# A change to a kernel

A Trainium2 kernel in raw Bass. Each change is traced through the code before it is run; then its result is given, and at the end why.

## The inputs

From the reference program:

~~~python
kernel_name = 'mk_gnn_resnorm_d2_gnn_r32_f093d8'
~~~

The reference program's inputs, by name, type and shape:

~~~text
x: float32 [50000, 128]
src: int32 [75000]
dst: int32 [75000]
L0_gnn_Wl0: float32 [128, 128]
L0_gnn_Wr0: float32 [128, 128]
L0_gnn_att0: float32 [128]
L0_gnn_b0: float32 [128]
L0_gnn_Wl1: float32 [128, 128]
L0_gnn_Wr1: float32 [128, 128]
L0_gnn_att1: float32 [128]
L0_gnn_b1: float32 [128]
L0_gnn_Wl2: float32 [128, 128]
L0_gnn_Wr2: float32 [128, 128]
L0_gnn_att2: float32 [128]
L0_gnn_b2: float32 [128]
L1_gnn_W1: float32 [128, 128]
L1_gnn_b1: float32 [128]
L1_gnn_WA: float32 [128, 128]
L1_gnn_WB: float32 [4, 128]
L1_gnn_W2: float32 [128, 256]
L1_gnn_b2: float32 [128]
~~~

## The kernel

This version passes the check below. Parts that the changes do not touch are left out, as marked.

~~~python
import concourse.bass as bass
from concourse import mybir
from contextlib import ExitStack
F32 = mybir.dt.float32
I32 = mybir.dt.int32
ALU = mybir.AluOpType
ACT = mybir.ActivationFunctionType
AX = mybir.AxisListType
P = 128
D = 128
N = 50000
E = 75000
MIX = 4
K = 8
COLS = -(-E // (P * 2 * K)) * 2 * K
CHUNKS = COLS // K
# ... lines 17 to 20 left out
NJ = N // P
KN = 3
NCHUNKS = NJ // KN
# ... lines 24 to 29 stand in the diff
    def __init__(self, eng, sem):
        self.eng, self.sem, self.n = eng, sem, 0
    def link(self, ins):
        self.n += 1
        ins.then_inc(self.sem, 1)
        self.eng.wait_ge(self.sem, self.n)
# ... lines 36 to 41 stand in the diff
        self.eng.sem_inc(self.sem, 1)
        self.eng.wait_ge(self.sem, self.n + 1)
        self.eng.sem_clear(self.sem)
        self.n = 0
def run_bodies(eng, count, body):
    body(0, first=True, last=False)
    with eng.Fori(1, count - 1, 1) as i:
        body(i, first=False, last=False)
    body(count - 1, first=False, last=True)
def build(nc, t, out):
    ctx = ExitStack()
    with ctx:
        def sb(name, shape, dt=F32):
            return ctx.enter_context(nc.sbuf_tensor(name, shape, dt))
        def sem(name):
# ... lines 57 to 63 stand in the diff
        ident = sb("ident", [P, P])
        ones = sb("ones", [P, P])
# ... lines 66 to 73 left out
        w2t = sb("w2t", [P, 2, D])
        b1_col = sb("b1_col", [P, 1])
# ... lines 76 to 81 stand in the diff
        mult = sb("mult", [P, COLS])
        head = sb("head", [P, COLS])
# ... lines 84 to 89 stand in the diff
        run_max = sb("run_max", [P, COLS + 1])
        run_sum = sb("run_sum", [P, COLS + 1])
        wide = sb("wide", [P, COLS])
        with ExitStack() as scope:
            edge_in = scope.enter_context(nc.sbuf_tensor("edge_in", [P, COLS + 2], I32))
            src_in = scope.enter_context(nc.sbuf_tensor("src_in", [P, COLS], I32))
            w_in = scope.enter_context(nc.sbuf_tensor("w_in", [P, 5 * D], F32))
# ... lines 97 to 107 stand in the diff
            weights_turned = sem("weights_turned")
            diag_made = sem("diag_made")
            nodes_spread = sem("nodes_spread")
            take_made = sem("take_made")
            take_turned = sem("take_turned")
            setup_chain = sem("setup_chain")
# ... lines 114 to 120 stand in the diff
                        sp.dma_start(edge_in[0:FULL, 1:COLS + 1], main).then_inc(edges_in, 16)
                        sp.dma_start(edge_in[FULL:FULL + 1, 1:REST + 1],
                                     dst[FULL * COLS:E].rearrange("(p c) -> p c", p=1)).then_inc(edges_in, 16)
                        sp.dma_start(edge_in[1:FULL + 1, 0:1], main[:, COLS - 1:COLS]).then_inc(edges_in, 16)
                        sp.dma_start(edge_in[0:FULL - 1, COLS + 1:COLS + 2], main[1:FULL, 0:1]).then_inc(edges_in, 16)
                        sp.dma_start(edge_in[FULL - 1:FULL, COLS + 1:COLS + 2],
                                     dst[FULL * COLS:FULL * COLS + 1].rearrange("(p c) -> p c", p=1)).then_inc(edges_in, 16)
                        sp.dma_start(src_in[0:FULL, :],
# ... lines 129 to 134 stand in the diff
                        for l in range(3):
                            act.dma_start(wlr[:, l, 0:D], t[f"L0_gnn_Wl{l}"]).then_inc(weights_in, 16)
                            act.dma_start(wlr[:, l, D:2 * D], t[f"L0_gnn_Wr{l}"]).then_inc(weights_in, 16)
                            act.dma_start(att[:, l, :], t[f"L0_gnn_att{l}"].unsqueeze(0).broadcast_to([P, D])).then_inc(weights_in, 16)
                            act.dma_start(gat_bias[:, l:l + 1], t[f"L0_gnn_b{l}"].unsqueeze(1)).then_inc(weights_in, 16)
                        act.dma_start(b1_col[:, :], t["L1_gnn_b1"].unsqueeze(1)).then_inc(weights_in, 16)
                    act.dma_start(b2_rows[:, :], t["L0_gnn_b2"].unsqueeze(0).broadcast_to([P, D])).then_inc(weights_in, 16)
# ... lines 142 to 156 left out
                def _(pe):
# ... lines 158 to 161 left out
                    pe.transpose(ps_w2[:, 0:MIX], w_in[0:MIX, 4 * D:5 * D], ident[0:MIX, 0:MIX]).then_inc(weights_turned, 1)
                    pe.wait_ge(diag_made, 1)
                    pe.matmul(ps_g[:, 0:P], ones[:, :], diag[:, :], start=True, stop=True).then_inc(nodes_spread, 1)
                    pe.wait_ge(take_made, 1)
                    pe.transpose(ps_g[:, P:2 * P], take[:, :], ident[:, :]).then_inc(take_turned, 1)
                @block.vector
                def _(dve):
# ... lines 169 to 174 stand in the diff
                    chain.mark(dve.tensor_copy(gather_idx[:, 0:COLS], src_in[:, ::-1]))
                    chain.link(dve.tensor_copy(edge_dst[:, :], edge_in[:, ::-1]))
                    here, before, after = edge_dst[:, 1:COLS + 1], edge_dst[:, 0:COLS], edge_dst[:, 2:COLS + 2]
# ... lines 178 to 185 left out
                    chain.link(dve.tensor_scalar(wide[:, :], wide[:, :], -1.0, 1.0, ALU.mult, ALU.add))
                    chain.link(dve.scalar_tensor_tensor(head[:, :], here, first_dst[:, 0:1], wide[:, :], ALU.is_equal, ALU.mult))
                    chain.link(dve.tensor_reduce(small[:, 0:1], head[:, :], AX.X, ALU.add))
# ... lines 189 to 194 stand in the diff
                    dve.wait_ge(consts_made, 4)
                    dve.tensor_scalar(diag[:, :], ident[:, :], first_dst[:, 0:1], None, ALU.mult).then_inc(diag_made, 1)
# ... lines 197 to 207 left out
        tables = [t["x"]] + gat_table
        signals = GatSignals(lambda name: sem(f"gat_{name}"))
        for l in range(3):
# ... lines 211 to 218 stand in the diff
                             dict(ident=ident, b2_rows=b2_rows, w1t=w1t, b1_col=b1_col))
        with ExitStack() as scope:
            mixing_pass(nc, scope, hidden, agg_table,
                        dict(ident=ident, gather_idx=gather_idx, scatter_idx=scatter_idx, cont=cont,
                             head=head, count=count, inv_count=inv_count,
                             fix_idx=fix_idx, take=take, wat=wat, wbt=wbt, wide=wide))
        with ExitStack() as scope:
            node_pass_out(nc, scope, agg_table, hidden, normed, out,
                          dict(ident=ident, ob_rows=ob_rows, w2t=w2t))
def gather(pool, dst, table, idx):
    return pool.indirect_dma_start(dst, None, table[:, :], bass.IndirectOffsetOnAxis(ap=idx, axis=0))
# ... lines 230 to 235 stand in the diff
        self.seed_turned = sem("seed_turned")
        self.seed_evacuated = sem("seed_evacuated")
        self.seed_projected = sem("seed_projected")
        self.idx_staged = sem("idx_staged")
        self.gathered = [sem(f"gathered{s}") for s in range(2)]
        self.turned = sem("turned")
        self.evacuated = sem("evacuated")
        self.projected = sem("projected")
        self.xlr_ready = sem("xlr_ready")
        self.summed = sem("summed")
        self.drop_ready = sem("drop_ready")
        self.grown_ready = sem("grown_ready")
# ... lines 248 to 254 stand in the diff
        self.fix_gathered = sem("fix_gathered")
        self.fix_scattered = sem("fix_scattered")
        self.fix_dve = sem("fix_dve")
        self.fix_pe = sem("fix_pe")
        self.fix_act = sem("fix_act")
def gat_layer(nc, scope, sg, l, table_in, table_out, w, att_rows, bias, c):
    def sb(name, shape, dt=F32):
        return scope.enter_context(nc.sbuf_tensor(f"g{l}_{name}", shape, dt))
    def ps(name):
        return scope.enter_context(nc.psum_tensor(f"g{l}_{name}", [P, 512], F32))
    rows = [sb(f"rows{s}", [P, K, D]) for s in range(2)]
    rows_t = [sb(f"rows_t{h}", [P, 4 * P]) for h in range(2)]
    xlr = [sb(f"xlr{s}", [P, K, 2 * D]) for s in range(2)]
    xr_kept = sb("xr_kept", [P, D])
    mixed = sb("mixed", [P, K, D])
    score = sb("score", [P, K])
# ... lines 271 to 283 stand in the diff
    ps_b = [ps(f"ps_b{j}") for j in range(2)]
    diag = sb("diag", [P, 2 * P])
    share = sb("share", [P, P + 1])
    share_t = sb("share_t", [P, P])
    fixed = sb("fixed", [P, D])
    st = sb("st", [P, 8])
    def activate(act, dst, src):
        if bias is None:
            return act.activation(dst, src, ACT.Copy)
# ... lines 293 to 328 stand in the diff
            pe.transpose(ps_b[0][:, 0:P], rows[1][:, 0, :], c["ident"][:, :]).then_inc(sg.seed_turned, 1)
            pe.wait_ge(sg.seed_evacuated, l + 1)
            pe.matmul(ps_b[0][:, P:2 * P], rows_t[0][:, 0:P], w[:, D:2 * D], start=True, stop=True).then_inc(sg.seed_projected, 1)
            def body(i, first, last):
                for s in range(2):
                    n = i * 2 + s
                    at = n + DONE
                    pe.wait_ge(sg.gathered[s], (i + (TURNS + 1)) * (16 * K))
                    for h in range(2):
                        if not (first and s == 0):
                            pe.wait_ge(sg.evacuated, at * 2 - 1 + h)
                        for k in range(4):
                            ins = pe.transpose(ps_t[h][:, k * P:(k + 1) * P], rows[s][:, 4 * h + k, :], c["ident"][:, :])
                        ins.then_inc(sg.turned, 1)
                    for j in range(4):
# ... lines 344 to 347 left out
                        for k in range(2):
                            kk = (2 * j + k) % 4
                            ins = pe.matmul(ps_x[j][:, k * 2 * D:(k + 1) * 2 * D],
# ... lines 351 to 354 left out
        def _(act):
# ... lines 356 to 370 left out
            def body(i, first, last):
                for s in range(2):
                    n = i * 2 + s
                    at = n + DONE
# ... lines 375 to 381 left out
                    for k in range(K):
                        act.wait_ge(sg.share_ready, at + 1)
                        act.activation(part[:, k, :], xlr[s][:, k, 0:D], ACT.Copy,
                                       scale=new_share[:, k:k + 1]).then_inc(sg.part_ready, 1)
            run_bodies(act, BODIES, body)
        @block.vector
        def _(dve):
# ... lines 389 to 463 stand in the diff
            own_max, own_sum, top, own_share, total, inv = (st[:, j:j + 1] for j in range(6))
            last_max, last_sum = c["run_max"][:, COLS:COLS + 1], c["run_sum"][:, COLS:COLS + 1]
            chain.mark(dve.tensor_scalar(diag[:, 0:P], c["ident"][:, :], last_max, None, ALU.mult))
            chain.settle()
            dve.tensor_scalar(diag[:, P:2 * P], c["ident"][:, :], last_sum, None, ALU.mult).then_inc(sg.fix_dve, 1)
            chain.link(dve.tensor_tensor(c["wide"][:, :], c["run_max"][:, 1:COLS + 1], c["head"][:, :], ALU.mult))
            chain.link(dve.tensor_reduce(own_max, c["wide"][:, :], AX.X, ALU.add))
            chain.link(dve.tensor_tensor(c["wide"][:, :], c["run_sum"][:, 1:COLS + 1], c["head"][:, :], ALU.mult))
            chain.link(dve.tensor_reduce(own_sum, c["wide"][:, :], AX.X, ALU.add))
# ... lines 473 to 500 left out
        def _(pe):
            pe.wait_ge(sg.fix_dve, 5 * l + 1)
            pe.matmul(ps_b[1][:, 0:2 * P], c["ones"][:, :], diag[:, :], start=True, stop=True).then_inc(sg.fix_pe, 1)
# ... lines 504 to 510 stand in the diff
    def chunk(self, lag):
        return self.i * self.unroll + (self.u - lag)
    def slot(self, lag, ring):
        return (self.u - lag) % ring
    def turn(self, lag, ring):
        return self.i * (self.unroll // ring) + (self.u - lag) // ring
    def live(self, lag):
        n = self.chunk(lag)
        return not isinstance(n, int) or 0 <= n < self.total
# ... lines 520 to 538 stand in the diff
def is_tail(n):
    return isinstance(n, int) and n == NCHUNKS
def node_cols(n):
    return 1 if is_tail(n) else KN
def node_rows(table, n, store=False):
# ... lines 544 to 549 left out
class RowNorm:
    def __init__(self, sb, sem, rows, ring):
        self.rows, self.ring = rows, ring
# ... lines 553 to 568 left out
    def squares(self, act, v, lag=0):
# ... lines 570 to 572 left out
        for j in range(k):
            ins = act.activation(self.sq[:, r, j, :], self.rows[r][:, j, :], ACT.Square,
# ... lines 575 to 586 left out
    def normalise(self, dve, chain, v):
        n, r, k = v.chunk(2), v.slot(2, self.ring), node_cols(v.chunk(2))
        dve.wait_ge(self.rstd_ready, n + 1)
        for j in range(k):
            ins = dve.tensor_scalar(self.rows[r][:, j, :], self.rows[r][:, j, :], self.neg_mean[r][:, j:j + 1],
# ... lines 592 to 596 left out
def node_pass_hidden(nc, scope, x, gat_out, normed, hidden, c):
    def sb(name, shape, dt=F32):
        return scope.enter_context(nc.sbuf_tensor(f"nh_{name}", shape, dt))
    def ps(name):
        return scope.enter_context(nc.psum_tensor(f"nh_{name}", [P, 512], F32))
    def sem(name):
        return scope.enter_context(nc.semaphore(f"nh_{name}"))
    R = 8
    L = R
    total = NCHUNKS + 1
# ... lines 607 to 612 left out
    ps_y, ps_h, ps_b = ([ps(f"{name}{s}") for s in range(2)] for name in ("ps_y", "ps_h", "ps_b"))
# ... lines 614 to 617 left out
    turned = sem("turned")
# ... lines 619 to 625 left out
    chain_sem = sem("chain")
# ... lines 627 to 629 left out
            def step(v):
                if v.live(0):
                    n, r, k = v.chunk(0), v.slot(0, L), node_cols(v.chunk(0))
                    wait(sp, added, n - L + 1)
                    sp.dma_start(x_in[r][:, 0:k, :], node_rows(x, n)).then_inc(loaded[r], 16)
                    sp.dma_start(g_in[r][:, 0:k, :], node_rows(gat_out, n)).then_inc(loaded[r], 16)
                if v.live(8):
                    n, r, k = v.chunk(8), v.slot(8, R), node_cols(v.chunk(8))
                    sp.wait_ge(norm.y_ready, n + 1)
                    sp.dma_start(node_rows(normed, n, True), y[r][store_lo(n):P, 0:k, :]).then_inc(stored_y[r], 16)
                if v.live(9):
                    n, r, k = v.chunk(9), v.slot(9, R), node_cols(v.chunk(9))
                    sp.wait_ge(h_ready, n + 1)
                    sp.dma_start(node_rows(hidden, n, True), h[r][store_lo(n):P, 0:k, :]).then_inc(stored_h[r], 16)
# ... lines 644 to 652 left out
            def step(v):
                if v.live(0):
                    n, r, k = v.chunk(0), v.slot(0, L), node_cols(v.chunk(0))
                    pool.wait_ge(loaded[r], (v.turn(0, L) + 1) * 32)
                    pool.tensor_tensor(g_in[r][:, 0:k, :], g_in[r][:, 0:k, :],
                                       c["b2_rows"][:, :].unsqueeze(1).broadcast_to([P, k, D]),
                                       ALU.add).then_inc(biased, 1)
                if v.live(1):
                    norm.rstds(pool, v)
# ... lines 662 to 665 left out
            def step(v):
                if v.live(0):
                    n, r, q, k = v.chunk(0), v.slot(0, R), v.slot(0, L), node_cols(v.chunk(0))
                    dve.wait_ge(biased, n + 2)
                    wait(dve, stored_y[r], v.turn(0, R) * 16)
                    wait(dve, turned, n - R + 1)
                    dve.tensor_tensor(y[r][:, 0:k, :], x_in[q][:, 0:k, :], g_in[q][:, 0:k, :], ALU.add).then_inc(added, 1)
                    dve.wait_ge(added, n + 1)
                    norm.sums(dve, chain, v)
                if v.live(1):
                    norm.variances(dve, v)
                if v.live(2):
                    norm.normalise(dve, chain, v)
# ... lines 679 to 724 left out
def mixing_pass(nc, scope, hidden, agg_table, c):
    def sb(name, shape, dt=F32):
        return scope.enter_context(nc.sbuf_tensor(f"mx_{name}", shape, dt))
    def ps(name):
        return scope.enter_context(nc.psum_tensor(f"mx_{name}", [P, 512], F32))
    def sem(name):
        return scope.enter_context(nc.semaphore(f"mx_{name}"))
    R = 4
    K = KM
    MD = MIX * D
    LATE = 5
    rows = [sb(f"rows{r}", [P, K, D]) for r in range(R)]
    gidx = [sb(f"gidx{r}", [P, K], I32) for r in range(R)]
    sidx = [sb(f"sidx{r}", [P, K], I32) for r in range(R)]
# ... lines 739 to 747 left out
    outs = [sb(f"outs{r}", [P, K, D]) for r in range(R)]
    states = sb("states", [P, MIX + 1])
    own_small = sb("own_small", [P, MIX + 1])
    total = sb("total", [P, MD])
    fixed = sb("fixed", [P, D])
# ... lines 753 to 756 left out
    ps_b = ps("ps_b")
    idx_staged = sem("idx_staged")
    gathered = [sem(f"gathered{r}") for r in range(R)]
    turned = sem("turned")
# ... lines 761 to 770 left out
    mixed = sem("mixed")
    outs_ready = sem("outs_ready")
    scattered = [sem(f"scattered{r}") for r in range(R)]
    chain_sem = sem("chain")
    pool_passed = sem("pool_passed")
    fix_pe, fix_act, fix_dve, fix_scattered = sem("fix_pe"), sem("fix_act"), sem("fix_dve"), sem("fix_scattered")
# ... lines 777 to 872 left out
                dve.tensor_copy(gidx[n][:, :], c["gather_idx"][:, n * K:(n + 1) * K]).then_inc(idx_staged, 1)
# ... lines 874 to 880 left out
                dve.tensor_scalar(gidx[r][:, :], c["gather_idx"][:, bass.ds(c0 + R * K, K)], 0.0, None,
                                  ALU.add).then_inc(idx_staged, 1)
                wait(dve, own_added, n - 1)
                dve.tensor_tensor(head_diag[s][:, :, :], c["ident"][:, :].unsqueeze(1).broadcast_to([P, K, P]),
                                  c["head"][:, now].unsqueeze(2).broadcast_to([P, K, P]), ALU.mult).then_inc(diag_ready, 1)
# ... lines 886 to 910 left out
                    chain.mark(dve.tensor_scalar(sidx[r][:, :], c["scatter_idx"][:, bass.ds(n * K, K)], 0.0, None, ALU.add))
# ... lines 912 to 924 left out
            def step(v):
                if v.live(2):
                    prepare(v)
                for j in range(MIX):
                    if v.live(2):
                        accumulate(v, j)
                    if v.live(3):
                        contract(v, j)
# ... lines 933 to 957 left out
                chain.link(dve.tensor_tensor(c["wide"][:, :], series, c["head"][:, :], ALU.mult))
                chain.link(dve.tensor_reduce(own_small[:, m:m + 1], c["wide"][:, :], AX.X, ALU.add))
# ... lines 960 to 969 left out
def node_pass_out(nc, scope, agg_table, hidden, normed, out, c):
    def sb(name, shape, dt=F32):
        return scope.enter_context(nc.sbuf_tensor(f"no_{name}", shape, dt))
    def ps(name):
        return scope.enter_context(nc.psum_tensor(f"no_{name}", [P, 512], F32))
    def sem(name):
        return scope.enter_context(nc.semaphore(f"no_{name}"))
    R = 4
    L = 8
    total = NCHUNKS + 1
# ... lines 980 to 987 left out
    turned = sem("turned")
# ... lines 989 to 993 left out
    chain_sem = sem("chain")
# ... lines 995 to 997 left out
            def step(v):
                if v.live(0):
                    n, r, k = v.chunk(0), v.slot(0, L), node_cols(v.chunk(0))
                    wait(sp, added, n - L + 1)
                    for tile, table in ((parts[0][r], agg_table), (parts[1][r], hidden), (x_in[r], normed)):
                        sp.dma_start(tile[:, 0:k, :], node_rows(table, n)).then_inc(loaded[r], 16)
                if v.live(8):
                    n, r, k = v.chunk(8), v.slot(8, R), node_cols(v.chunk(8))
                    sp.wait_ge(norm.y_ready, n + 1)
                    sp.dma_start(node_rows(out, n, True), y[r][store_lo(n):P, 0:k, :]).then_inc(stored[r], 16)
# ... lines 1008 to 1014 left out
            def step(v):
                if v.live(0):
                    n, r, k = v.chunk(0), v.slot(0, L), node_cols(v.chunk(0))
                    pool.wait_ge(loaded[r], (v.turn(0, L) + 1) * 48)
                    pool.tensor_tensor(x_in[r][:, 0:k, :], x_in[r][:, 0:k, :],
                                       c["ob_rows"][:, :].unsqueeze(1).broadcast_to([P, k, D]),
                                       ALU.add).then_inc(biased, 1)
                if v.live(1):
                    norm.rstds(pool, v)
# ... lines 1024 to 1047 left out
            def step(v):
                if v.live(0):
                    n, s, k = v.chunk(0), v.slot(0, 2), node_cols(v.chunk(0))
                    for a in range(2):
                        act.wait_ge(turned, n * 2 + 1 + a)
                        wait(act, projected, n - 1)
                        act.activation(feat_t[a][s][:, 0:k * P], ps_f[a][s][:, 0:k * P], ACT.Gelu).then_inc(feat_ready, 1)
                if v.live(2):
                    norm.squares(act, v, 2)
# ... lines 1057 to 1092 left out
~~~

## The check

Each version is built for the chip and then run in the instruction-level simulator with its race detector on. The run must end, and the outputs must be finite and agree with the reference within bounds. A version can fail by a data race, a semaphore race, a deadlock, NaN or inf, wrong values, a read of memory that it has not written, or a refusal by the build. The simulator fills memory that was never written with NaN and refuses most reads of bytes that still belong to an earlier tile. The race detector takes semaphore waits and drains, with what follows from them, as order. Queue order serves between TensorE's matmuls and transposes, except in the row-tile case below; on another engine it does not order a compute instruction's write after an earlier compute instruction's read, whatever the distance. It also counts as data races, when nothing orders them, two engines on one PSUM bank and 32-partition quadrant, reads included; two matmuls from different row tiles of one tiling mode into one bank and quadrant; and two Pool instructions in which different Q7 cores both read or both write the same 16 partitions, the cores being counted from each operand's start partition. A wait on an engine's compute instruction covers its earlier compute instructions. Most reads of SBUF or PSUM bytes last written under another tensor's name are refused, padding included.

## Change 1, to the kernel above

~~~diff
--- before.py
+++ after.py
@@ -24,6 +24,11 @@
 TAIL = N - P * NJ
 BIG = 1.0e30
 SKIP = 65536.0
+PAIRS = COLS // 2
+KP = K // 2
+DUMP = N + 2
+ALONE = DUMP + 2 * P
+GAT_ROWS = ALONE + 2 * P
 EPS = 1e-05
 SLOPE = 0.2
 class Chain:
@@ -36,6 +41,10 @@
     def mark(self, ins):
         self.n += 1
         ins.then_inc(self.sem, 1)
+        return self.n
+    def after(self, n):
+        if n is not None:
+            self.eng.wait_ge(self.sem, n)
     def settle(self):
         self.eng.wait_ge(self.sem, self.n)
     def restart(self):
@@ -57,7 +66,7 @@
             return ctx.enter_context(nc.semaphore(name))
         def dram(name, shape):
             return nc.dram_tensor(name, shape, F32, kind="Internal").ap()
-        gat_table = [dram(f"gat_table{l}", (N, D)) for l in range(3)]
+        gat_table = [dram(f"gat_table{l}", (GAT_ROWS, D)) for l in range(3)]
         normed = dram("normed", (N, D))
         hidden = dram("hidden", (N, D))
         agg_table = dram("agg_table", (N, D))
@@ -76,6 +85,8 @@
         edge_dst = sb("edge_dst", [P, COLS + 2])
         gather_idx = sb("gather_idx", [P, COLS + 2 * K], I32)
         scatter_idx = sb("scatter_idx", [P, COLS], I32)
+        pair_idx = sb("pair_idx", [P, PAIRS], I32)
+        pick = sb("pick", [P, 3, PAIRS], I32)
         inherit = sb("inherit", [P, COLS], I32)
         cont = sb("cont", [P, COLS])
         pen = sb("pen", [P, COLS])
@@ -84,6 +95,7 @@
         count = sb("count", [P, COLS + 1])
         inv_count = sb("inv_count", [P, COLS])
         first_node = sb("first_node", [P, 1], I32)
+        own_row = sb("own_row", [P, 1], I32)
         fix_idx = sb("fix_idx", [P, 1], I32)
         take = sb("take", [P, P])
         take_pen = sb("take_pen", [P, P])
@@ -97,11 +109,15 @@
             first_dst = scope.enter_context(nc.sbuf_tensor("first_dst", [P, 1], F32))
             diag = scope.enter_context(nc.sbuf_tensor("diag", [P, P], F32))
             tri = scope.enter_context(nc.sbuf_tensor("tri", [P, P], F32))
-            small = scope.enter_context(nc.sbuf_tensor("small", [P, 4], F32))
+            small = scope.enter_context(nc.sbuf_tensor("small", [P, 8], F32))
+            both, only, dst_diff, pair_dst = (scope.enter_context(nc.sbuf_tensor(name, [P, PAIRS], F32))
+                                              for name in ("both", "only", "dst_diff", "pair_dst"))
             ps_w = scope.enter_context(nc.psum_tensor("ps_w", [P, 4 * D], F32))
             ps_w2 = scope.enter_context(nc.psum_tensor("ps_w2", [P, 4 * D], F32))
             ps_g = scope.enter_context(nc.psum_tensor("ps_g", [P, 4 * D], F32))
+            zeros = scope.enter_context(nc.sbuf_tensor("zeros", [P, 4 * D], F32))
             padded = sem("padded")
+            zeroed = sem("zeroed")
             edges_in = sem("edges_in")
             weights_in = sem("weights_in")
             consts_made = sem("consts_made")
@@ -114,7 +130,7 @@
             with nc.Block() as block:
                 @block.sync
                 def _(sp):
-                    sp.wait_ge(padded, 2)
+                    sp.wait_ge(padded, 3)
                     dst, src = t["dst"], t["src"]
                     main = dst[0:FULL * COLS].rearrange("(p c) -> p c", c=COLS)
                     with nc.allow_non_contiguous_dma(reason="one word of each run"):
@@ -129,6 +145,10 @@
                                      src[0:FULL * COLS].rearrange("(p c) -> p c", c=COLS)).then_inc(edges_in, 16)
                         sp.dma_start(src_in[FULL:FULL + 1, 0:REST],
                                      src[FULL * COLS:E].rearrange("(p c) -> p c", p=1)).then_inc(edges_in, 16)
+                    for table in gat_table:
+                        sp.dma_start(table[N:DUMP, :], zeros[0:2, 0:D]).then_inc(zeroed, 16)
+                        sp.dma_start(table[DUMP:GAT_ROWS, :].rearrange("(p j) d -> p (j d)", p=P), zeros[:, :]).then_inc(zeroed, 16)
+                    sp.wait_ge(zeroed, 16 * 6)
                 @block.scalar
                 def _(act):
                     with nc.allow_non_contiguous_dma(reason="biases, a word for each partition"):
@@ -169,6 +189,7 @@
                     chain = Chain(dve, setup_chain)
                     dve.memset(edge_in[:, :], N).then_inc(padded, 1)
                     dve.memset(src_in[:, :], 0).then_inc(padded, 1)
+                    dve.memset(zeros[:, :], 0.0).then_inc(padded, 1)
                     dve.wait_ge(edges_in, 16 * 7)
                     chain.mark(dve.memset(gather_idx[:, COLS:COLS + 2 * K], 0))
                     chain.mark(dve.memset(count[:, 0:1], 0.0))
@@ -189,6 +210,38 @@
                     chain.link(dve.tensor_scalar(small[:, 1:2], small[:, 0:1], -SKIP, SKIP, ALU.mult, ALU.add))
                     chain.mark(dve.tensor_tensor(fix_idx[:, :], first_dst[:, :], small[:, 1:2], ALU.add))
                     chain.mark(dve.tensor_scalar(first_node[:, :], first_dst[:, :], float(N - 1), None, ALU.min))
+                    def pairs(ap):
+                        p2 = ap.rearrange("p (c t) -> p c t", t=2)
+                        return p2[:, :, 0], p2[:, :, 1]
+                    (end_a, end_b), (dst_a, dst_b), (head_a, head_b) = pairs(wide[:, :]), pairs(here), pairs(head[:, :])
+                    chain.mark(dve.tensor_copy(pick[:, 1, :], end_a))
+                    chain.mark(dve.tensor_copy(pick[:, 2, :], end_b))
+                    chain.link(dve.tensor_tensor(both[:, :], end_a, end_b, ALU.mult))
+                    chain.mark(dve.tensor_scalar(pick[:, 0, :], both[:, :], -1.0, 1.0, ALU.mult, ALU.add))
+                    chain.link(dve.tensor_tensor(only[:, :], end_a, both[:, :], ALU.subtract))
+                    chain.link(dve.tensor_tensor(dst_diff[:, :], dst_a, dst_b, ALU.subtract))
+                    chain.link(dve.tensor_tensor(dst_diff[:, :], dst_diff[:, :], only[:, :], ALU.mult))
+                    chain.link(dve.tensor_tensor(pair_dst[:, :], dst_b, dst_diff[:, :], ALU.add))
+                    dve.wait_ge(consts_made, 4)
+                    chain.link(dve.tensor_reduce(small[:, 2:3], tri[:, :], AX.X, ALU.add))
+                    chain.link(dve.tensor_scalar(small[:, 3:4], small[:, 2:3], 2.0, float(DUMP), ALU.mult, ALU.add))
+                    chain.link(dve.tensor_scalar(small[:, 4:5], small[:, 2:3], 2.0, float(ALONE), ALU.mult, ALU.add))
+                    chain.link(dve.tensor_tensor(only[:, :], only[:, :], end_b, ALU.add))
+                    chain.link(dve.tensor_scalar(only[:, :], only[:, :], -1.0, 1.0, ALU.mult, ALU.add))
+                    chain.link(dve.tensor_scalar(dst_diff[:, :], pair_dst[:, :], -1.0, small[:, 3:4], ALU.mult, ALU.add))
+                    chain.link(dve.tensor_tensor(dst_diff[:, :], dst_diff[:, :], only[:, :], ALU.mult))
+                    chain.link(dve.tensor_tensor(pair_dst[:, :], pair_dst[:, :], dst_diff[:, :], ALU.add))
+                    chain.link(dve.tensor_tensor(only[:, :], head_a, head_b, ALU.add))
+                    chain.link(dve.tensor_scalar(both[:, :], both[:, :], -1.0, 1.0, ALU.mult, ALU.add))
+                    chain.link(dve.tensor_tensor(only[:, :], only[:, :], both[:, :], ALU.mult))
+                    chain.link(dve.tensor_scalar(dst_diff[:, :], pair_dst[:, :], -1.0, small[:, 4:5], ALU.mult, ALU.add))
+                    chain.link(dve.tensor_tensor(dst_diff[:, :], dst_diff[:, :], only[:, :], ALU.mult))
+                    chain.mark(dve.tensor_tensor(pair_idx[:, :], pair_dst[:, :], dst_diff[:, :], ALU.add))
+                    chain.link(dve.tensor_reduce(small[:, 5:6], only[:, :], AX.X, ALU.add))
+                    chain.link(dve.tensor_tensor(small[:, 6:7], small[:, 4:5], first_dst[:, :], ALU.subtract))
+                    chain.link(dve.scalar_tensor_tensor(small[:, 6:7], small[:, 6:7], small[:, 5:6], first_dst[:, :], ALU.mult, ALU.add))
+                    chain.link(dve.tensor_tensor(small[:, 7:8], small[:, 6:7], small[:, 3:4], ALU.subtract))
+                    chain.mark(dve.scalar_tensor_tensor(own_row[:, :], small[:, 7:8], small[:, 0:1], small[:, 3:4], ALU.mult, ALU.add))
                     chain.link(dve.memset(wide[:, :], 1.0))
                     chain.link(dve.tensor_tensor_scan(count[:, 1:COLS + 1], cont[:, :], wide[:, :], 0.0, ALU.mult, ALU.add))
                     chain.mark(dve.reciprocal(inv_count[:, :], count[:, 1:COLS + 1]))
@@ -211,8 +264,8 @@
             with ExitStack() as scope:
                 gat_layer(nc, scope, signals, l, tables[l], tables[l + 1], wlr[:, l, :], att[:, l, :],
                           gat_bias[:, l - 1:l] if l else None,
-                          dict(ident=ident, ones=ones, gather_idx=gather_idx, scatter_idx=scatter_idx,
-                               inherit=inherit, pen=pen, mult=mult, head=head, first_node=first_node,
+                          dict(ident=ident, ones=ones, gather_idx=gather_idx, inherit=inherit, pen=pen, mult=mult, head=head, first_node=first_node,
+                               own_row=own_row, pair_idx=pair_idx, pick=pick,
                                fix_idx=fix_idx, take_pen=take_pen, run_max=run_max, run_sum=run_sum, wide=wide))
         with ExitStack() as scope:
             node_pass_hidden(nc, scope, t["x"], gat_table[2], normed, hidden,
@@ -230,6 +283,8 @@
 def scatter(pool, table, idx, rows):
     return pool.indirect_dma_start(table[:, :], bass.IndirectOffsetOnAxis(ap=idx, axis=0), rows, None,
                                    bounds_check=N - 1, oob_is_err=False)
+def scatter_block(pool, table, idx, rows):
+    return pool.indirect_dma_start(table[:, :], bass.IndirectOffsetOnAxis(ap=idx, axis=0), rows, None)
 class GatSignals:
     def __init__(self, sem):
         self.seed_gathered = sem("seed_gathered")
@@ -248,7 +303,7 @@
         self.share_ready = sem("share_ready")
         self.part_ready = sem("part_ready")
         self.outs_ready = sem("outs_ready")
-        self.scattered = [sem(f"scattered{s}") for s in range(2)]
+        self.scattered = sem("scattered")
         self.chain = sem("chain")
         self.pool_passed = sem("pool_passed")
         self.dve_passed = sem("dve_passed")
@@ -271,13 +326,15 @@
     drop = sb("drop", [P, 2 * K])
     grown = sb("grown", [P, 2 * K])
     inv_sum = sb("inv_sum", [P, K])
-    old_share = sb("old_share", [P, K])
+    old_share = [sb(f"old_share{s}", [P, K]) for s in range(2)]
     new_share = sb("new_share", [P, K])
     tmp = sb("tmp", [P, K])
     part = sb("part", [P, K, D])
-    outs = [sb(f"outs{s}", [P, K, D]) for s in range(2)]
-    gidx = [sb(f"gidx{s}", [P, K], I32) for s in range(2)]
-    sidx = [sb(f"sidx{s}", [P, K], I32) for s in range(2)]
+    second = sb("second", [P, KP, D])
+    blocks = [sb(f"blocks{s}", [P, KP, 2, D]) for s in range(2)]
+    gidx = [sb(f"gidx{r}", [P, K], I32) for r in range(4)]
+    sidx = [sb(f"sidx{s}", [P, KP], I32) for s in range(2)]
+    picked = sb("picked", [P, 3, KP], I32)
     mask = sb("mask", [P, K], I32)
     ps_t = [ps(f"ps_t{h}") for h in range(2)]
     ps_x = [ps(f"ps_x{j}") for j in range(4)]
@@ -293,36 +350,41 @@
         return act.activation(dst, src, ACT.Relu, bias=bias)
     BODIES = CHUNKS // 2
     DONE, TURNS = l * CHUNKS, l * BODIES
+    STAGED = l * (CHUNKS // 4 * 4 + 4)
     with nc.Block() as block:
         @block.gpsimd
         def _(pool):
             gather(pool, rows[1][:, 0, :], table_in, c["first_node"][:, 0:1]).then_inc(sg.seed_gathered, 16)
-            def gather_chunk(s):
-                for k in range(K):
-                    gather(pool, rows[s][:, k, :], table_in, gidx[s][:, k:k + 1]).then_inc(sg.gathered[s], 16)
-            def scatter_chunk(s):
-                for k in range(K):
-                    scatter(pool, table_out, sidx[s][:, k:k + 1], outs[s][:, k, :]).then_inc(sg.scattered[s], 16)
-            pool.wait_ge(sg.idx_staged, DONE + 1)
-            gather_chunk(0)
-            pool.wait_ge(sg.seed_turned, l + 1)
-            pool.wait_ge(sg.idx_staged, DONE + 2)
-            gather_chunk(1)
-            def body(i, first, last):
-                for s in range(2):
-                    n = i * 2 + s
-                    at = n + DONE
-                    if not last:
-                        pool.wait_ge(sg.turned, (at + 1) * 2)
-                        pool.wait_ge(sg.idx_staged, at + 3)
-                        pool.sem_inc(sg.pool_passed, 1)
-                        gather_chunk(s)
-                    pool.wait_ge(sg.outs_ready, at + 1)
+            pool.wait_ge(sg.idx_staged, STAGED + 1)
+            scatter(pool, table_out, c["fix_idx"][:, 0:1], fixed[:, :]).then_inc(sg.fix_scattered, 16)
+            def step(v):
+                if v.live(0):
+                    n, s, r = v.chunk(0), v.slot(0, 2), v.slot(0, 4)
+                    if not isinstance(n, int) or n >= 2:
+                        pool.wait_ge(sg.turned, (n + (DONE - 1)) * 2)
+                    elif n == 1:
+                        pool.wait_ge(sg.seed_turned, l + 1)
+                    pool.wait_ge(sg.idx_staged, n + (STAGED + 1))
                     pool.sem_inc(sg.pool_passed, 1)
-                    scatter_chunk(s)
-            run_bodies(pool, BODIES, body)
-            for s in range(2):
-                pool.wait_ge(sg.scattered[s], 16 * K * (TURNS + BODIES))
+                if v.live(4):
+                    pool.wait_ge(sg.outs_ready, v.chunk(4) + (DONE + 1))
+                    pool.sem_inc(sg.pool_passed, 1)
+                    if isinstance(v.chunk(4), int) and v.chunk(4) == 0:
+                        pool.wait_ge(sg.fix_scattered, 16 * (2 * l + 1))
+                for j in range(KP):
+                    if v.live(4):
+                        n, s = v.chunk(4), v.slot(4, 2)
+                        if not (isinstance(n, int) and n == 0 and j == 0):
+                            pool.wait_ge(sg.scattered, n * (16 * KP) + (DONE * KP + j) * 16)
+                            pool.sem_inc(sg.pool_passed, 1)
+                        scatter_block(pool, table_out, sidx[s][:, j:j + 1],
+                                      blocks[s][:, j, :, :].rearrange("p a d -> p (a d)")).then_inc(sg.scattered, 16)
+                    if v.live(0):
+                        s, r = v.slot(0, 2), v.slot(0, 4)
+                        for k in (2 * j, 2 * j + 1):
+                            gather(pool, rows[s][:, k, :], table_in, gidx[r][:, k:k + 1]).then_inc(sg.gathered[s], 16)
+            pipeline(pool, CHUNKS, 4, 4, 4, step)
+            pool.wait_ge(sg.scattered, 16 * KP * (DONE + CHUNKS))
         @block.tensor
         def _(pe):
             pe.wait_ge(sg.seed_gathered, 16 * (l + 1))
@@ -389,75 +451,166 @@
             chain = Chain(dve, sg.chain)
             chain.mark(dve.memset(c["run_max"][:, 0:1], -BIG))
             chain.mark(dve.memset(c["run_sum"][:, 0:1], 0.0))
-            chain.mark(dve.memset(outs[1][:, K - 1, :], 0.0))
-            dve.tensor_copy(gidx[0][:, :], c["gather_idx"][:, 0:K]).then_inc(sg.idx_staged, 1)
-            dve.tensor_copy(gidx[1][:, :], c["gather_idx"][:, K:2 * K]).then_inc(sg.idx_staged, 1)
+            chain.mark(dve.memset(second[:, KP - 1, :], 0.0))
+            chain.mark(dve.memset(blocks[1][:, KP - 1, 0, :], 0.0))
+            chain.link(dve.memset(fixed[:, :], 0.0))
+            for r in range(4):
+                dve.tensor_copy(gidx[r][:, :], c["gather_idx"][:, r * K:(r + 1) * K]).then_inc(sg.idx_staged, 1)
             dve.wait_ge(sg.seed_projected, l + 1)
             chain.mark(dve.tensor_copy(xr_kept[:, :], ps_b[0][:, P:2 * P]))
             chain.settle()
             chain.restart()
-            def body(i, first, last):
-                for s in range(2):
-                    n = i * 2 + s
-                    at = n + DONE
-                    c0 = n * K
-                    now = bass.ds(c0, K)
-                    new = bass.ds(c0 + 1, K)
-                    run_max, run_sum = c["run_max"], c["run_sum"]
-                    if not last:
-                        dve.wait_ge(sg.gathered[s], (i + (TURNS + 1)) * (16 * K))
-                        dve.tensor_scalar(gidx[s][:, :], c["gather_idx"][:, bass.ds(c0 + 2 * K, K)], 0.0, None,
+            run_max, run_sum = c["run_max"], c["run_sum"]
+            done = {}
+            def inherit_xr(v, k):
+                s = v.slot(0, 2)
+                prev = xr_kept[:, :] if k == 0 else xlr[s][:, k - 1, D:2 * D]
+                chain.after(done.get("xr"))
+                done["xr"] = chain.mark(dve.copy_predicated(xlr[s][:, k, D:2 * D],
+                                                            mask[:, k:k + 1].broadcast_to([P, D]), prev))
+            def state(v, k):
+                n, s, j = v.chunk(1), v.slot(1, 2), k // 2
+                if k % 2 == 0:
+                    prev, to = second[:, (j - 1) % KP, :], blocks[s][:, j, 1, :]
+                else:
+                    prev, to = blocks[s][:, j, 1, :], second[:, j, :]
+                dve.wait_ge(sg.part_ready, n * K + (DONE * K + k + 1))
+                chain.after(done.get("state"))
+                done["state"] = chain.mark(dve.scalar_tensor_tensor(to, prev, old_share[s][:, k:k + 1], part[:, k, :],
+                                                                    ALU.mult, ALU.add))
+            def choose(v, j, part_of):
+                if not v.live(1):
+                    return
+                s = v.slot(1, 2)
+                low, high = blocks[s][:, j, 0, :], blocks[s][:, j, 1, :]
+                kept = blocks[1 - s][:, KP - 1, 0, :] if j == 0 else blocks[s][:, j - 1, 0, :]
+                def where(row):
+                    return picked[:, row, j:j + 1].broadcast_to([P, D])
+                if part_of == 0:
+                    chain.after(done.get("low"))
+                    done["copied"] = chain.mark(dve.tensor_copy(low, kept))
+                elif part_of == 1:
+                    chain.after(done["copied"])
+                    done["first"] = chain.mark(dve.copy_predicated(low, where(1), high))
+                elif part_of == 2:
+                    chain.after(done["first"])
+                    done["high"] = chain.mark(dve.copy_predicated(high, where(0), kept))
+                else:
+                    chain.after(done["first"])
+                    if j == KP - 1:
+                        chain.after(done["high"])
+                    ins = dve.copy_predicated(low, where(2), second[:, j, :])
+                    if j < KP - 1:
+                        done["low"] = chain.mark(ins)
+                    else:
+                        ins.then_inc(sg.outs_ready, 1)
+            def step(v):
+                new_chunk, old_chunk = v.live(0), v.live(1)
+                n, s = v.chunk(0), v.slot(0, 2)
+                at = n + DONE
+                now, new = bass.ds(n * K, K), bass.ds(n * K + 1, K)
+                if new_chunk:
+                    dve.wait_ge(sg.gathered[s], (v.turn(0, 2) + (TURNS + 1)) * (16 * K))
+                    if not isinstance(n, int) or n < CHUNKS // 4 * 4:
+                        dve.tensor_scalar(gidx[v.slot(0, 4)][:, :], c["gather_idx"][:, bass.ds((n + 4) * K, K)], 0.0, None,
                                           ALU.add).then_inc(sg.idx_staged, 1)
-                    chain.link(dve.tensor_copy(mask[:, :], c["inherit"][:, now]))
-                    dve.wait_ge(sg.xlr_ready, (at + 1) * 4)
+                    chain.after(done.get("xr"))
+                    done["mask"] = chain.mark(dve.tensor_copy(mask[:, :], c["inherit"][:, now]))
+                if old_chunk:
+                    m, q = v.chunk(1), v.slot(1, 2)
+                    if not isinstance(m, int) or m >= 2:
+                        dve.wait_ge(sg.scattered, (m + (DONE - 1)) * (16 * KP))
+                    if not isinstance(m, int) or m >= 1:
+                        dve.wait_ge(sg.outs_ready, m + DONE)
+                    chain.mark(dve.tensor_scalar(sidx[q][:, :], c["pair_idx"][:, bass.ds(m * KP, KP)], 0.0, None, ALU.add))
+                    done["picked"] = chain.mark(dve.tensor_copy(picked[:, :, :], c["pick"][:, :, bass.ds(m * KP, KP)]))
+                if new_chunk:
+                    dve.wait_ge(sg.xlr_ready, at * 4 + 4)
+                    chain.after(done["mask"])
                     dve.sem_inc(sg.dve_passed, 1)
-                    for k in range(K):
-                        prev = xr_kept[:, :] if k == 0 else xlr[s][:, k - 1, D:2 * D]
-                        chain.link(dve.copy_predicated(xlr[s][:, k, D:2 * D],
-                                                       mask[:, k:k + 1].broadcast_to([P, D]), prev))
-                    chain.link(dve.tensor_copy(xr_kept[:, :], xlr[s][:, K - 1, D:2 * D]))
+                for k in range(K):
+                    if new_chunk:
+                        inherit_xr(v, k)
+                    if old_chunk:
+                        state(v, k)
+                if old_chunk:
+                    chain.after(done["state"])
+                if new_chunk:
+                    chain.after(done["xr"])
+                    done["kept"] = chain.mark(dve.tensor_copy(xr_kept[:, :], xlr[s][:, K - 1, D:2 * D]))
+                choose(v, 0, 0)
+                if new_chunk:
+                    chain.after(done["kept"])
                     dve.tensor_tensor(mixed[:, :, :], xlr[s][:, :, 0:D], xlr[s][:, :, D:2 * D], ALU.add).then_inc(sg.summed, 1)
+                choose(v, 0, 1)
+                if new_chunk:
                     dve.wait_ge(sg.summed, at + 1)
-                    chain.link(dve.scalar_tensor_tensor(mixed[:, :, :], mixed[:, :, :], SLOPE, mixed[:, :, :], ALU.mult, ALU.max))
-                    chain.link(dve.tensor_tensor(mixed[:, :, :], mixed[:, :, :],
-                                                 att_rows.unsqueeze(1).broadcast_to([P, K, D]), ALU.mult))
-                    chain.link(dve.tensor_reduce(score[:, :], mixed[:, :, :], AX.X, ALU.add))
-                    chain.link(dve.tensor_tensor_scan(run_max[:, new], c["pen"][:, now], score[:, :],
-                                                      run_max[:, bass.ds(c0, 1)], ALU.add, ALU.max))
+                    chain.mark(dve.scalar_tensor_tensor(mixed[:, :, :], mixed[:, :, :], SLOPE, mixed[:, :, :], ALU.mult, ALU.max))
+                    leaky = chain.n
+                choose(v, 0, 2)
+                if new_chunk:
+                    chain.after(leaky)
+                    weighted = chain.mark(dve.tensor_tensor(mixed[:, :, :], mixed[:, :, :],
+                                                            att_rows.unsqueeze(1).broadcast_to([P, K, D]), ALU.mult))
+                choose(v, 0, 3)
+                if new_chunk:
+                    chain.after(weighted)
+                    scored = chain.mark(dve.tensor_reduce(score[:, :], mixed[:, :, :], AX.X, ALU.add))
+                choose(v, 1, 0)
+                if new_chunk:
+                    if not isinstance(n, int) or n >= 1:
+                        dve.wait_ge(sg.share_ready, at)
+                    chain.after(scored)
+                    top = chain.mark(dve.tensor_tensor_scan(run_max[:, new], c["pen"][:, now], score[:, :],
+                                                            run_max[:, bass.ds(n * K, 1)], ALU.add, ALU.max))
+                choose(v, 1, 1)
+                if new_chunk:
+                    chain.after(top)
                     chain.mark(dve.tensor_tensor(drop[:, K:2 * K], score[:, :], run_max[:, new], ALU.subtract))
-                    chain.link(dve.tensor_tensor(tmp[:, :], run_max[:, now], c["pen"][:, now], ALU.add))
+                    sunk = chain.mark(dve.tensor_tensor(tmp[:, :], run_max[:, now], c["pen"][:, now], ALU.add))
+                choose(v, 1, 2)
+                if new_chunk:
+                    chain.after(sunk)
                     dve.tensor_tensor(drop[:, 0:K], tmp[:, :], run_max[:, new], ALU.subtract).then_inc(sg.drop_ready, 1)
+                choose(v, 1, 3)
+                for part_of in range(3):
+                    choose(v, 2, part_of)
+                if new_chunk:
                     dve.wait_ge(sg.grown_ready, at + 1)
-                    chain.link(dve.tensor_tensor(grown[:, K:2 * K], grown[:, K:2 * K], c["mult"][:, now], ALU.mult))
-                    chain.link(dve.tensor_tensor_scan(run_sum[:, new], grown[:, 0:K], grown[:, K:2 * K],
-                                                      run_sum[:, bass.ds(c0, 1)], ALU.mult, ALU.add))
-                    chain.mark(dve.reciprocal(inv_sum[:, :], run_sum[:, new]))
-                    chain.link(dve.tensor_tensor(tmp[:, :], grown[:, 0:K], run_sum[:, now], ALU.mult))
-                    chain.link(dve.tensor_tensor(old_share[:, :], tmp[:, :], inv_sum[:, :], ALU.mult))
+                    fresh = chain.mark(dve.tensor_tensor(grown[:, K:2 * K], grown[:, K:2 * K], c["mult"][:, now], ALU.mult))
+                choose(v, 2, 3)
+                if new_chunk:
+                    chain.after(fresh)
+                    total = chain.mark(dve.tensor_tensor_scan(run_sum[:, new], grown[:, 0:K], grown[:, K:2 * K],
+                                                              run_sum[:, bass.ds(n * K, 1)], ALU.mult, ALU.add))
+                choose(v, 3, 0)
+                if new_chunk:
+                    chain.after(total)
+                    inverse = chain.mark(dve.reciprocal(inv_sum[:, :], run_sum[:, new]))
+                    carried = chain.mark(dve.tensor_tensor(tmp[:, :], grown[:, 0:K], run_sum[:, now], ALU.mult))
+                choose(v, 3, 1)
+                if new_chunk:
+                    chain.after(carried)
+                    chain.mark(dve.tensor_tensor(old_share[s][:, :], tmp[:, :], inv_sum[:, :], ALU.mult))
+                choose(v, 3, 2)
+                if new_chunk:
+                    chain.settle()
                     dve.tensor_tensor(new_share[:, :], grown[:, K:2 * K], inv_sum[:, :], ALU.mult).then_inc(sg.share_ready, 1)
-                    if not first:
-                        dve.wait_ge(sg.scattered[s], (i + TURNS) * (16 * K))
-                    chain.link(dve.tensor_scalar(sidx[s][:, :], c["scatter_idx"][:, now], 0.0, None, ALU.add))
-                    for k in range(K):
-                        prev = outs[1 - s][:, K - 1, :] if k == 0 else outs[s][:, k - 1, :]
-                        dve.wait_ge(sg.part_ready, at * K + (k + 1))
-                        ins = dve.scalar_tensor_tensor(outs[s][:, k, :], prev, old_share[:, k:k + 1], part[:, k, :],
-                                                       ALU.mult, ALU.add)
-                        if k < K - 1:
-                            chain.link(ins)
-                        else:
-                            ins.then_inc(sg.outs_ready, 1)
-                    dve.wait_ge(sg.outs_ready, at + 1)
+                choose(v, 3, 3)
+            def settle():
+                chain.settle()
                 chain.restart()
-            run_bodies(dve, BODIES, body)
+                done.clear()
+            pipeline(dve, CHUNKS, 4, 1, 4, step, settle)
+            dve.wait_ge(sg.outs_ready, DONE + CHUNKS)
     with nc.Block() as block:
         @block.gpsimd
         def _(pool):
-            gather(pool, fixed[:, :], table_out, c["first_node"][:, 0:1]).then_inc(sg.fix_gathered, 16)
+            gather(pool, fixed[:, :], table_out, c["own_row"][:, 0:1]).then_inc(sg.fix_gathered, 16)
             pool.wait_ge(sg.fix_dve, 5 * l + 5)
             pool.wait_ge(sg.fix_gathered, 16 * (l + 1))
             scatter(pool, table_out, c["fix_idx"][:, 0:1], fixed[:, :]).then_inc(sg.fix_scattered, 16)
-            pool.wait_ge(sg.fix_scattered, 16 * (l + 1))
+            pool.wait_ge(sg.fix_scattered, 16 * (2 * l + 2))
         @block.vector
         def _(dve):
             chain = Chain(dve, sg.chain)
@@ -504,7 +657,7 @@
             pe.wait_ge(sg.fix_dve, 5 * l + 3)
             pe.transpose(ps_b[0][:, 0:P], share[:, 0:P], c["ident"][:, :]).then_inc(sg.fix_pe, 1)
             pe.wait_ge(sg.fix_dve, 5 * l + 4)
-            pe.matmul(ps_b[1][:, 2 * P:3 * P], share_t[:, :], outs[1][:, K - 1, :], start=True, stop=True).then_inc(sg.fix_pe, 1)
+            pe.matmul(ps_b[1][:, 2 * P:3 * P], share_t[:, :], second[:, KP - 1, :], start=True, stop=True).then_inc(sg.fix_pe, 1)
 class Step:
     def __init__(self, i, u, unroll, total):
         self.i, self.u, self.unroll, self.total = i, u, unroll, total
@@ -520,19 +673,17 @@
 def pipeline(eng, total, unroll, lags, ring, step, after=None):
     first = -(-(lags + ring) // unroll)
     last = total // unroll
-    for v in range(first * unroll):
-        step(Step(v // unroll, v % unroll, unroll, total))
-        if after:
-            after()
-    with eng.Fori(first, last, 1) as i:
-        for u in range(unroll):
+    def group(i, steps):
+        for u in range(steps):
             step(Step(i, u, unroll, total))
         if after:
             after()
-    for v in range(last * unroll, total + lags):
-        step(Step(v // unroll, v % unroll, unroll, total))
-        if after:
-            after()
+    for i in range(first):
+        group(i, unroll)
+    with eng.Fori(first, last, 1) as i:
+        group(i, unroll)
+    for v in range(last * unroll, total + lags, unroll):
+        group(v // unroll, min(unroll, total + lags - v))
 def wait(eng, sem, value):
     if not isinstance(value, int) or value > 0:
         eng.wait_ge(sem, value)
~~~

### Trace

**1. The hunks.**
- Constants PAIRS, KP, DUMP, ALONE and GAT_ROWS.
- `Chain.mark` returns its count; `Chain.after` waits for one.
- gat tables grow to GAT_ROWS rows.
- New `pair_idx`, `pick`, `own_row`; `small` has 8 columns; four setup temporaries; `zeros` and `zeroed`.
- SP zeroes the extra rows of each table; DVE builds the pair indices.
- `scatter_block` writes 2*D words per index. One `scattered` semaphore replaces two.
- gat tiles: `old_share` x2, `second`, `blocks` x2, `gidx` x4, `sidx` [P,4], `picked`.
- Pool and DVE bodies become pipelines; the fix gather uses `own_row`; PE's last matmul reads `second`.
- `pipeline` calls `after` once per group everywhere.

**2. Sizes.** COLS = 37*16 = 592, CHUNKS = 74, PAIRS = 296, KP = 4. FULL and REST are left out; the load slices imply 126 and 408. DUMP = 50002, ALONE = 50258, GAT_ROWS = 50514. `table[DUMP:GAT_ROWS]` is 512 rows, seen as [128, 512], which matches `zeros`. Two more rows come from `zeros[0:2, 0:D]`. There are six DMAs, and `wait_ge(zeroed, 16 * 6)` counts them. `padded` gets three memsets, and SP waits for 3. Space grows by about 4.7 KiB persistent and 2 to 3 KiB in the layer, so no sum is needed.

**3. Pair index.** `wide` after `-1.0, 1.0` is the end-of-run flag that `head` multiplies. Columns run in descending dst.
- Both end: the index is dst_b; low is state b and high is state a. This needs dst_a = dst_b+1. The old version filled table_out only at run ends and the later pass loads its rows, so every node has an edge and the runs are contiguous.
- Only a: the index is dst_a, low is state a, and `where(0)` puts `kept` in high. `kept` is the last completed node, which is dst_a+1.
- Only b: likewise at dst_b.
- None: DUMP plus twice the row sum.

Can the first completed node write a wrong row dst+1 with the initial zero? Its flag `(head_a+head_b)*(1-both)` sends that pair to ALONE, and `own_row` follows it there. Without a head, `own_row` is the DUMP row, which was zeroed. Partition 126's pad run ends at column 183, so that pair goes to ALONE. Its next pair can write row 50000 as high, and that row exists. All values stay far below 2^24, so fp32 is exact.

**4. Row sum of `tri`.** Its making is left out. A strict triangle gives 0..127 and a largest row of ALONE+254+1 = 50513, the last one. An inclusive triangle would put one partition's ALONE rows past the end; the printed lines do not show which it is. The four constants are waited for first.

**5. Setup order.** The `pick` copies read `wide`, and the later `memset(wide)` comes after many links, each waiting for the full count. Rewrites of `only`, `both` and `dst_diff` also follow links. `own_row` is marked before later links. Nothing is open here.

**6. idx_staged.** Four copies, then one per n < 72, give 76 per layer, which is STAGED's step. Gather n waits for n+1 and uses gidx[n%4]. Chunk 5 was staged at DVE step 1 as the sixth increment. Chunk 73 needs 74. The last staged slice ends at 76*8 = 608 = COLS+2*K. The overwrite of gidx[n%4] follows the wait for chunk n's gathers.

**7. Pool's other waits.** Gather n waits for `turned` (n-1)*2, which is chunk n-2; chunk 1 waits for the seed. Scatter n, part j waits for n*64+16j, so all earlier scatters have landed. That orders overlapping two-row blocks. Within one DMA the partitions' rows are disjoint: the highest row of p is first_dst(p), and p+1's completed nodes start above it. The zero scatter of `fixed` follows a linked memset and is waited for at 2l+1; the final one at 2l+2.

**8. Deadlock?** DVE step m+1 waits for the scatters of m-2, issued at Pool step m+2. That step needs `turned` for m, `idx_staged` m+3 and `outs_ready` m-2. DVE has finished step m, so ACT has evacuated m; the indices came at step m-2 and the outputs at step m-1. No cycle appears in the printed lines. Tail: DVE runs 72, 73, 74; Pool runs 72..75 then 76, 77. All 74 chunks are scattered.

**9. State chain.** An even k reads `second[j-1]` and writes high; an odd k reads high and writes `second[j]`. Each waits for the one before. All eight finish before `choose(v, 0, 0)`. Can `where(0)` spoil high too early? Part 2 waits for `first`, and the states' reads of high are complete. Chunk m's first state follows `outs_ready` of m-1, which covers the last read of `second`, `picked` and the low rows. `sidx` and `blocks[s]` are protected by the scatter wait. The final `outs_ready` instruction waits for `first` and `high` of j = 3.

**10. Buffers shared with ACT.** `part` is single. ACT rewrites it after `share_ready` of n, issued after `chain.settle()`, which covers the states of n-1. `new_share` is rewritten after all part_ready of n-1. Is `inv_sum` rewritten under the previous `new_share` read? `dve.wait_ge(sg.share_ready, at)` closes that. `tmp`'s second write follows `grown_ready`, which follows the read that raised `drop_ready`. `drop` is rewritten after ACT's earlier grown signal. ACT's reads of xlr[s] are covered by part_ready before the next share. Several ACT waits are in left-out lines; one on `outs_ready` could matter and cannot be tested.

**11. Group ends.** `settle` waits, restarts the chain and clears `done`. Instructions outside the chain are summed, drop, share and outs. Each has its own semaphore wait before reuse, across the group edge too. Slot and turn agree: chunk 4i+u has turn 2i+u//2 and parity u%2; for lag 1 the parity is (u-1)%2.

**12. `pipeline` in the other passes.** Prologue and tail steps now restart once per group, as the loop already did. Counts reset consistently. A hazard covered only by the old per-step restart in a left-out norm line is possible, but nothing printed shows one.

**13. Operands.** `scatter_block` hands a [P, 256] row source to a table of 128-word rows. The index scales by the row and the run covers the next row. The Trainium skill does not say how this form is sized; the intended meaning is plain and rows stay in the table. The largest index plus 1 is 50513. `picked` is int32 as `mask` is. `node_rows` on the larger table is left out. The final PE matmul reads `second[:, KP-1, :]`, the last state, which choose never alters.

**14. Weighing.** No fault was found in the printed lines. The riskiest new access is the overlapping two-row scatter, closed by `pool.wait_ge(sg.scattered, n * (16 * KP) + ...)` and by the ALONE rows. What remains open is `tri`, `node_rows`, the left-out ACT waits, the block DMA form and the regrouped restarts. The forecast is a pass.

Verdict before the run: it passes the check (chance of passing: 77 in 100).

### Result

The version passed the check.

## Why change 1 passed

A near version failed with a data race:

~~~text
RaceCondition: Single-core race (core 0)
WRITE(g1_gidx0) without proper synchronization with prior op READ(g1_gidx0) that updates gat_gathered0 to 4752, but this WRITE only waited on gat_gathered0 >= 4736.
Prior Instruction I-3405 :  PL DMACopy out=[dt.float32@g1_rows0_set:[[1024, 128], [1, 128]]] in=[dt.float32@gat_table0_set:[[128, 50514], [1, 128]], dt.int32@g1_gidx0_set:[[8, 128], [1, 1]], R[Pool_last_index_3403]] queue=qPoolDynamic mode=Copy oob_is_err=True cce_op=AluOpType.bypass single_packet=False ant_dge_precooked=False  update:S[gat_gathered0]+=16
[cut]
~~~

From that version to this one (the hunks that bear on the fault; 7 others are left out):

~~~diff
--- before.py
+++ after.py
@@ -344,8 +351,11 @@
     BODIES = CHUNKS // 2
     DONE, TURNS = l * CHUNKS, l * BODIES
+    STAGED = l * (CHUNKS // 4 * 4 + 4)
     with nc.Block() as block:
         @block.gpsimd
         def _(pool):
             gather(pool, rows[1][:, 0, :], table_in, c["first_node"][:, 0:1]).then_inc(sg.seed_gathered, 16)
+            pool.wait_ge(sg.idx_staged, STAGED + 1)
+            scatter(pool, table_out, c["fix_idx"][:, 0:1], fixed[:, :]).then_inc(sg.fix_scattered, 16)
             def step(v):
                 if v.live(0):
@@ -355,9 +365,11 @@
                     elif n == 1:
                         pool.wait_ge(sg.seed_turned, l + 1)
-                    pool.wait_ge(sg.idx_staged, n + (DONE + 1))
+                    pool.wait_ge(sg.idx_staged, n + (STAGED + 1))
                     pool.sem_inc(sg.pool_passed, 1)
                 if v.live(4):
                     pool.wait_ge(sg.outs_ready, v.chunk(4) + (DONE + 1))
                     pool.sem_inc(sg.pool_passed, 1)
+                    if isinstance(v.chunk(4), int) and v.chunk(4) == 0:
+                        pool.wait_ge(sg.fix_scattered, 16 * (2 * l + 1))
                 for j in range(KP):
                     if v.live(4):
~~~

The easiest place to break is the cumulative `idx_staged` count, which carries from layer to layer. DVE makes four copies, then one for each chunk 0 to 71. In the `Fori` (groups 2 to 17, chunks 8 to 71) n is not an int, so the guard always stages there; in the tail, chunks 72 and 73 stage nothing. That is 76 per layer, and `STAGED = l * (CHUNKS // 4 * 4 + 4)` adds 76. In layer 1, Pool first waits for 77, which only that layer's first copy can supply.

The near version waited for `n + (DONE + 1)`, and DONE grows by 74. Layer 1's chunk 0 therefore asked for 75 when layer 0 had already left 76, so its gather could read `g1_gidx0` before DVE wrote it. The message fits: layer 0 ends `gathered0` at 37·8·16 = 4736, and the first layer-1 gather raises it to 4752. The unordered write is the initial `tensor_copy` to `gidx[0]`: the next write of that tile, in step 0, comes after a wait for 38·8·16 = 4864. The near version's staging lines are not printed, so its 76 is taken from this version; the message shows that layer 0's count already met the wait for 75. The printed lines that cure this are the changed offset and, for `gidx[0]`, also the added wait for `STAGED + 1`.

The deciding rule comes from the code and message: Pool's index wait must need this layer's own increment.

The trace in hindsight. The forecast was right. Step 6 decided it: it counted "76 per layer, which is STAGED's step", and the recount agrees. Step 11 is false where it says "Instructions outside the chain are summed, drop, share and outs": the `gidx` staging with `idx_staged` is a fifth, ordered by the `gathered` wait instead. Steps 4, 10, 12 and 13 leaned on left-out lines (`tri`, the ACT waits, the norm lines, `node_rows`) or on an unstated DMA form. The pass settles these for this simulator and input; nothing was run on a chip. Step 14 named the two-row scatter as riskiest, while the near version failed on the index count that step 6 had closed.

To carry over. When a semaphore runs on across layers and staging moves into a pipelined loop, count the increments per layer as emitted, the guard being always true for a loop variable, and compare with the offset that the waiting engine adds per layer.
